# A change to a kernel

A Trainium2 kernel in raw Bass. Each change is traced through the code before it is run; then its result is given, and at the end why.

## The inputs

From the reference program:

~~~python
kernel_name = 'mk_early_fusion_d1_tok_img768_r4_c3cc66'
~~~

The reference program's inputs, by name, type and shape:

~~~text
x: float32 [8, 3, 512, 192]
txt: float32 [8, 32, 192]
L0_tok_freq_bands: float32 [6]
L0_tok_W: float32 [192, 6912]
L0_attn_w_qkv: float32 [12, 3, 192, 64]
L0_attn_w_o: float32 [768, 192]
L0_ffn_phi: float32 [4, 256, 192]
L0_ffn_w1: float32 [4, 192, 768]
L0_ffn_b1: float32 [4, 768]
L0_ffn_w2: float32 [4, 768, 192]
L0_ffn_b2: float32 [4, 192]
~~~

## The kernel

This version passes the check below. Parts that the changes do not touch are left out, as marked.

~~~python
from contextlib import ExitStack
import concourse.bass as bass
from concourse import mybir
F32 = mybir.dt.float32
F32R = mybir.dt.float32r
ACT = mybir.ActivationFunctionType
ALU = mybir.AluOpType
AXX = mybir.AxisListType.X
AXXY = mybir.AxisListType.XY
P = 128
NB, NX, NT, D = 8, 512, 32, 192
N = NX + NT
TQ = [128, 128, 128, 128, 32]
NTILE = len(TQ)
HALF = N // 2
D1 = D - P
BANDS = 6
CH = 5
# ... lines 19 to 21 left out
TWO_PI = 6.2831845
HALF_PI = 1.5707963
NH, HD = 12, 64
NP = NH // 2
NE, NS, FH = 4, 256, 768
ES = NE * NS
NM = ES // P
FM = FH // P
class Tally:
    def __init__(self, sem, per):
        self.sem, self.per = sem, per
    def start(self, eng, ahead=0):
        if self.per > ahead:
            eng.sem_inc(self.sem, self.per - ahead)
    def wait(self, eng, it, k):
        eng.wait_ge(self.sem, it * self.per + (self.per + k))
def tok_phase(nc, sem, h, aps):
    x_d, w_d, f_d, txt_d = aps
    NU = CH * 3
# ... lines 41 to 44 left out
    with ExitStack() as ctx:
        def sb(name, shape, dt=F32):
            return ctx.enter_context(nc.sbuf_tensor(name, shape, dt))
# ... lines 48 to 51 left out
        whole = sb("tok_whole", [P, 2, NX])
# ... lines 53 to 57 left out
        w_in = sem("tok_w_in")
        f_in = sem("tok_f_in")
        txt_in = sem("tok_txt_in")
        const_ok = sem("tok_const_ok")
# ... lines 62 to 131 left out
        def _(act):
# ... lines 133 to 135 left out
            with act.Fori(0, NB) as b:
                for u in range(NU):
                    c, s = u // 3, u % SLOTS
                    feat_used.wait(act, b, u - SLOTS + 1)
                    if c < CH - 1:
# ... lines 141 to 144 left out
                        act.activation(feat[:, s, 1, :, :], absturn[:, s, :, :], ACT.Sin, bias=sc[:, 2:3],
                                       scale=-TWO_PI).then_inc(feat_ok.sem, 1)
                    else:
                        abs_ok.wait(act, b, u + 1)
                        act.activation(feat[:, s, 0, :, :], turn[:, s, :, :], ACT.Sin, bias=sc[:, 1:2],
                                       scale=sc[:, 0:1]).then_inc(feat_ok.sem, 1)
# ... lines 151 to 178 left out
def rows_of(h, batch, t, c0=0, c1=D):
    rows = h[0:TQ[t], bass.ds(batch * NTILE + t, 1), c0:c1]
    return rows.rearrange("p o d -> p (o d)")
class LayerNorm:
    def __init__(self, sem, name, h, hn, stats, mv, rstd):
        self.h, self.hn, self.stats, self.mv, self.rstd = h, hn, stats, mv, rstd
# ... lines 185 to 187 left out
        self.rstd_ok = Tally(sem(name + "_rstd"), 2)
        self.hn_ok = Tally(sem(name + "_hn"), NTILE)
        self.taken = sem(name + "_taken")
    def start(self, dve, ahead):
        for s in (self.stats_ok, self.mv_ok, self.hn_ok):
            s.start(dve, s.per if ahead else 0)
    def sums(self, dve, batch, t):
        dve.bn_stats(self.stats[0:TQ[t], t, :], rows_of(self.h, batch, t)).then_inc(self.stats_ok.sem, 1)
    def moments(self, dve, it, t):
        self.stats_ok.wait(dve, it, t + 1)
        take_wait(dve, self.taken)
        dve.bn_aggr(self.mv[0:TQ[t], t, :], self.stats[0:TQ[t], t, :]).then_inc(self.mv_ok.sem, 1)
    def scale(self, pool, it):
        self.mv_ok.wait(pool, it, NTILE)
        take_wait(pool, self.taken)
        pool.tensor_scalar(self.rstd[:, 0, :], self.mv[:, :, 1], EPS, None, ALU.add).then_inc(self.rstd_ok.sem, 1)
        self.rstd_ok.wait(pool, it, 1)
        pool.tensor_tensor(self.rstd[:, 1, :], self.rstd[:, 0, :], self.rstd[:, 2, :],
                           ALU.pow).then_inc(self.rstd_ok.sem, 1)
    def apply(self, dve, it, batch, t):
        self.rstd_ok.wait(dve, it, 2)
        for c0, c1, o in self.pieces:
            last = dve.tensor_scalar(self.hn[0:TQ[t], t, o:o + c1 - c0], rows_of(self.h, batch, t, c0, c1),
                                     self.mv[0:TQ[t], t, 0:1], self.rstd[0:TQ[t], 1, t:t + 1],
                                     ALU.subtract, ALU.mult)
        last.then_inc(self.hn_ok.sem, 1)
    def whole(self, dve, it, batch):
        for t in range(NTILE):
            self.sums(dve, batch, t)
        for t in range(NTILE):
            self.moments(dve, it, t)
        for t in range(NTILE):
            self.apply(dve, it, batch, t)
def ahead(it):
    return isinstance(it, int)
def take_wait(eng, taken):
    eng.sem_inc(taken, 1)
# ... lines 225 to 252 left out
def swapped(steps, first, second):
    out, at = [], None
    for s in steps:
# ... lines 256 to 258 left out
        else:
            out.append(s)
            at = len(out) - 1 if s[0] == second else None
    return out
def attn_phase(nc, sem, h, aps):
# ... lines 264 to 272 left out
    NSLOT, NBANK = len(slot_of), len(bank_of)
    with ExitStack() as ctx:
        def sb(name, shape, dt=F32):
            return ctx.enter_context(nc.sbuf_tensor(name, shape, dt))
        def ps(name, shape):
            return ctx.enter_context(nc.psum_tensor(name, shape, F32))
        ident = sb("at_ident", [P, P])
        hn = sb("at_hn", [P, NTILE, 2 * P])
# ... lines 281 to 283 left out
        x0h, x0l, x1s = (sb(n, [P, N], F32R) for n in ("at_x0h", "at_x0l", "at_x1s"))
        w0h, w0l, w1h = (sb(n, [P, W3], F32R) for n in ("at_w0h", "at_w0l", "at_w1h"))
# ... lines 286 to 290 left out
        q_s = sb("at_q_s", [P, 2, 2, N], F32R)
# ... lines 292 to 297 left out
        slots = [ps(f"at_slot{i}", [P, 2, 512]) for i in range(2)]
# ... lines 299 to 301 left out
        w_in = [sem(f"at_w_in{i}") for i in range(3)]
        ident_ok = sem("at_ident_ok")
        w_hi, w_lo, w_sent = sem("at_w_hi"), sem("at_w_lo"), sem("at_const")
        ln = LayerNorm(sem, "at_ln", h, hn, stats, mv, rstd)
# ... lines 306 to 309 left out
        tr_h, tr_l = Tally(sem("at_tr_h"), 2), Tally(sem("at_tr_l"), 2)
        v_h, v_l = Tally(sem("at_v_h"), NTILE), Tally(sem("at_v_l"), NTILE)
        proj_h, proj_l = Tally(sem("at_proj_h"), NH), Tally(sem("at_proj_l"), NH)
        stacked = [Tally(sem(f"at_stacked{i}"), NP // 2 * 128) for i in range(2)]
# ... lines 314 to 319 left out
        taken = sem("at_taken")
        pro_full = sem("at_pro_full")
# ... lines 322 to 326 left out
        def full_wait(eng, it, step):
            if ahead(it):
                eng.wait_ge(pro_full, PRO.index(step) + 1)
            else:
                slot_full.wait(eng, it, slot_of[step] + 1)
# ... lines 332 to 342 left out
        def wait_slot_free(eng, b, k):
# ... lines 344 to 346 left out
            unit = slot_users[(k - back) % NSLOT]
            kind = unit[0]
            tally, count = {
# ... lines 350 to 354 left out
            tally.wait(eng, b, count - (tally.per if k < back else 0))
        def wait_bank_free(eng, b, k):
            prev = (k - 2) % NBANK
            unit = list(bank_of)[prev]
            if unit[0] == "T":
                ptr_l.wait(eng, b, unit[1] * 6 + unit[2] + 1 - (ptr_l.per if k < 2 else 0))
            else:
                added.wait(eng, b, 2 * unit[1] + 2 - (added.per if k < 2 else 0))
        @block.sync
        def _(sp):
            stacked[0].start(sp, 128)
            stacked[1].start(sp)
            sp.dma_start(stage[:, 0:W3], w0_d).then_inc(w_in[0], 16)
            sp.dma_start(stage[:, W3:2 * W3], w1_d).then_inc(w_in[1], 16)
            sp.wait_ge(w_lo, 2)
            sp.dma_start(stage[:, 0:NH * D], wo_d).then_inc(w_in[2], 16)
            def stack(it, p):
                s = stacked[p % 2].sem
                a, z = slice(0, HD), slice(HD, P)
                proj_l.wait(sp, it, qk_index[("QK", p, 0)] + 1)
                for dst, src in ((q_s[a, p % 2, 0], qk_h[a, 0]), (q_s[z, p % 2, 0], q_l[a]),
                                 (q_s[z, p % 2, 1], qk_h[z, 0]), (q_s[a, p % 2, 1], q_l[z])):
                    sp.dma_start(dst.bitcast(F32), src.bitcast(F32)).then_inc(s, 16)
                proj_h.wait(sp, it, qk_index[("QK", p, 1)] + 1)
                for dst, src in ((k_s[a, p % 2, 0], qk_h[a, 1]), (k_s[z, p % 2, 0], qk_h[a, 1]),
                                 (k_s[z, p % 2, 1], qk_h[z, 1]), (k_s[a, p % 2, 1], qk_h[z, 1])):
                    sp.dma_start(dst.bitcast(F32), src.bitcast(F32)).then_inc(s, 16)
            stack(-1, 0)
            with sp.Fori(0, NB) as b:
                for p in [*range(1, NP), 0]:
                    stack(b, p)
        @block.gpsimd
        def _(pool):
            ln.rstd_ok.start(pool, 2)
            pool.memset(ident[:, :], 0.0).then_inc(ident_ok, 1)
            pool.memset(rstd[:, :, :], -0.5).then_inc(ident_ok, 1)
            pool.memset(mv[:, :, :], 1.0).then_inc(ident_ok, 1)
            pool.memset(rowsum[:, :, :], 1.0).then_inc(ident_ok, 1)
            pool.wait_ge(ident_ok, 4)
            pool.affine_select(out=ident[:, :], in_=ident[:, :], compare_op=ALU.not_equal, fill=1.0, base=0,
                               pattern=[[-1, P]], channel_multiplier=1).then_inc(ident_ok, 1)
            ln.scale(pool, -1)
            with pool.Fori(0, NB) as b:
                ln.scale(pool, b)
        @block.scalar
        def _(act):
            for s in (v_h, exp_ok, ptr_h, out_h):
                s.start(act)
            tr_h.start(act, 2)
            proj_h.start(act, 2)
            act.wait_ge(w_in[0], 16)
            act.activation(w0h[:, :], stage[:, 0:W3], ACT.Copy).then_inc(w_hi, 1)
            act.wait_ge(w_in[1], 16)
            act.activation(w1h[:, :], stage[:, W3:2 * W3], ACT.Copy).then_inc(w_hi, 1)
            act.wait_ge(w_in[2], 16)
            act.activation(woh[:, :, :].rearrange("p h d -> p (h d)"), stage[:, 0:NH * D],
                           ACT.Copy).then_inc(w_hi, 1)
            act.wait_ge(ident_ok, 5)
            act.wait_ge(w_lo, 3)
            def run(order, b):
                for step in order:
                    kind = step[0]
                    if kind == "TR":
                        full_wait(act, b, step)
                        src = slots[slot_of[step] % 2][:, :, :].rearrange("p a n -> p (a n)")[:, 0:N]
                        act.activation((x1s if step[1] else x0h)[:, :], src, ACT.Copy).then_inc(tr_h.sem, 1)
                    elif kind == "V":
                        t = step[1]
                        v_full.wait(act, b, t + 1)
                        for a in range(2):
                            src = v_halves(t)[a][0:TQ[t], 0:6 * HD].rearrange("p (h n) -> p h n", n=HD)
                            last = act.activation(v_s[0:TQ[t], t, 6 * a:6 * a + 6, 0:HD], src, ACT.Copy)
                        last.then_inc(v_h.sem, 1)
                    elif kind == "QK":
                        p, m = step[1:]
                        full_wait(act, b, step)
                        if not ahead(b):
                            stacked[pair_before(p) % 2].wait(act, b, stack_count(pair_before(p)))
                        act.activation(qk_h[:, m, :].rearrange("p (a n) -> p a n", a=2), slot_view(slot_of[step], P, HALF),
                                       ACT.Copy, scale=(0.125 if m == 0 else 1.0)).then_inc(proj_h.sem, 1)
# ... lines 435 to 447 left out
                    elif kind == "PV" and step[2] == NTILE - 1:
                        o_full.wait(act, b, step[1] + 1)
                        act.activation(o_h[:, :].rearrange("p (a n) -> p a n", a=2), o_ps[:, :, 0:HALF],
                                       ACT.Copy).then_inc(out_h.sem, 1)
# ... lines 452 to 455 left out
        def _(dve):
# ... lines 457 to 461 left out
            dve.wait_ge(w_hi, 1)
            dve.tensor_tensor(w0l[:, :], stage[:, 0:W3], w0h[:, :].bitcast(F32), ALU.subtract).then_inc(w_lo, 1)
            dve.wait_ge(w_hi, 2)
            dve.tensor_tensor(w1l[:, :], stage[0:D1, W3:2 * W3], w1h[0:D1, :].bitcast(F32),
                              ALU.subtract).then_inc(w_lo, 1)
            dve.wait_ge(w_hi, 3)
            dve.tensor_tensor(wol[:, :, :].rearrange("p h d -> p (h d)"), stage[:, 0:NH * D],
                              woh[:, :, :].rearrange("p h d -> p (h d)").bitcast(F32),
                              ALU.subtract).then_inc(w_lo, 1)
            dve.wait_ge(ident_ok, 5)
            def run(order, b):
                for step in order:
                    kind = step[0]
                    if kind in ("LS", "LM", "LA"):
                        following = (b + 1) % NB
# ... lines 477 to 482 left out
                    if kind == "TR":
                        m = step[1]
                        src = slots[slot_of[step] % 2][:, :, :].rearrange("p a n -> p (a n)")
                        tr_h.wait(dve, b, m + 1)
                        if m == 0:
                            dve.tensor_tensor(x0l[:, :], src[:, 0:N], x0h[:, :].bitcast(F32),
                                              ALU.subtract).then_inc(tr_l.sem, 1)
                        else:
                            dve.tensor_tensor(x1s[D1:P, :], src[D1:P, 0:N], x1s[D1:P, :].bitcast(F32),
                                              ALU.subtract).then_inc(tr_l.sem, 1)
                    elif kind == "V":
                        t = step[1]
                        v_h.wait(dve, b, t + 1)
                        for a in range(2):
                            src = v_halves(t)[a][0:TQ[t], 0:6 * HD].rearrange("p (h n) -> p h n", n=HD)
# ... lines 498 to 501 left out
                    elif kind == "QK":
                        p, m = step[1:]
                        proj_h.wait(dve, b, qk_index[step] + 1)
                        low = (k_l[:, p % 2, :] if m else q_l[:, :]).rearrange("p (a n) -> p a n", a=2)
                        dve.scalar_tensor_tensor(low, slot_view(slot_of[step], P, HALF), (1.0 if m else 0.125),
                                                 qk_h[:, m, :].rearrange("p (a n) -> p a n", a=2).bitcast(F32),
                                                 ALU.mult, ALU.subtract).then_inc(proj_l.sem, 1)
                    elif kind == "S":
                        n, i = step[1:]
                        tq = TQ[i]
                        full_wait(dve, b, step)
# ... lines 513 to 524 left out
                    elif kind == "PV" and step[2] == NTILE - 1:
                        out_h.wait(dve, b, step[1] + 1)
                        dve.tensor_tensor(o_l[:, :].rearrange("p (a n) -> p a n", a=2), o_ps[:, :, 0:HALF],
                                          o_h[:, :].rearrange("p (a n) -> p a n", a=2).bitcast(F32),
                                          ALU.subtract).then_inc(out_l.sem, 1)
                    elif kind == "Y":
# ... lines 531 to 533 left out
                        full_wait(dve, b, step)
                        for t, tq in enumerate(TQ):
                            if t < 4:
                                src = slots[slot_of[step] % 2][0:tq, t // 2, (t % 2) * D:(t % 2 + 1) * D]
                            else:
                                bank_full.wait(dve, b, bank_of[step] + 1)
                                src = banks[bank_of[step] % 2][0:tq, 0:D]
                            row = rows_of(h, b, t)
# ... lines 542 to 549 left out
        def _(pe):
            for s in (slot_full, bank_full, o_full, v_full):
                s.start(pe)
            pe.wait_ge(w_lo, 3)
            pe.wait_ge(ident_ok, 5)
            def run(order, b):
                for step in order:
                    kind = step[0]
                    done = slot_full.sem if not ahead(b) else pro_full
                    if step in slot_of:
                        slot = slots[slot_of[step] % 2]
                        if not ahead(b):
                            wait_slot_free(pe, b, slot_of[step])
                        elif PRO.index(step) == 1:
                            tr_l.wait(pe, b, 1)
                        elif PRO.index(step) == 3:
                            proj_l.wait(pe, b, qk_index[step])
                    if kind == "TR":
                        m = step[1]
                        ln.hn_ok.wait(pe, b, NTILE)
                        take_wait(pe, taken)
                        flat = slot[:, :, :].rearrange("p a n -> p (a n)")
# ... lines 572 to 575 left out
                    elif kind == "V":
                        t = step[1]
                        if t == 0:
                            tr_l.wait(pe, b, 0)
# ... lines 580 to 585 left out
                        rows = slice(t * P, t * P + TQ[t])
                        for a in range(2):
                            cols = slice(2 * NH * HD + a * 6 * HD, 2 * NH * HD + (a + 1) * 6 * HD)
# ... lines 589 to 595 left out
                    elif kind == "QK":
                        p, m = step[1:]
                        if p == 0:
                            tr_l.wait(pe, b, 2)
                        cols = slice(m * NH * HD + p * P, m * NH * HD + (p + 1) * P)
                        for a in range(2):
                            rows = slice(a * HALF, (a + 1) * HALF)
# ... lines 603 to 608 left out
                    elif kind == "S":
                        n, i = step[1:]
                        tq, par, e = TQ[i], n // 2 % 2, n % 2
                        if i == 0 and e == 0:
                            stacked[par].wait(pe, b, stack_count(n // 2))
# ... lines 614 to 622 left out
                    elif kind == "T":
# ... lines 624 to 629 left out
                        take_wait(pe, taken)
# ... lines 631 to 641 left out
                    elif kind == "PV":
# ... lines 643 to 648 left out
                        for a in range(2):
                            q = slice(a * HALF, (a + 1) * HALF)
# ... lines 651 to 654 left out
                        if t == NTILE - 1:
                            last.then_inc(o_full.sem, 1)
                    elif kind == "Y":
                        n = step[1]
                        out_l.wait(pe, b, n + 1)
                        for t, tq in enumerate(TQ):
                            if t < 4:
                                dst = slot[0:tq, t // 2, (t % 2) * D:(t % 2 + 1) * D]
                            else:
                                wait_bank_free(pe, b, bank_of[step])
                                dst = banks[bank_of[step] % 2][0:tq, 0:D]
                            rows = slice(t * P, t * P + tq)
                            for j, (lhs, rhs) in enumerate(((o_h, woh), (o_l, woh), (o_h, wol))):
                                last = pe.matmul(dst, lhs[:, rows], rhs[:, n, :], start=(j == 0), stop=(j == 2))
                            if t == 3:
                                last.then_inc(done, 1)
                        last.then_inc(bank_full.sem, 1)
# ... lines 672 to 718 stand in the diff
        rc_ok = Tally(sem("ff_rc_ok"), 1)
        maxd = Tally(sem("ff_maxd"), NM)
        disp_exp = Tally(sem("ff_disp_exp"), NM)
        rd_ok = Tally(sem("ff_rd_ok"), NM)
# ... lines 723 to 729 stand in the diff
        sent = Tally(sem("ff_sent"), 32)
        block = ctx.enter_context(nc.Block())
        def normalise(dve, b, m):
            disp_exp.wait(dve, b, m + 1)
            dve.reciprocal(rd[:, m:m + 1], sumd[:, m:m + 1]).then_inc(rd_ok.sem, 1)
            rd_ok.wait(dve, b, m + 1)
# ... lines 736 to 783 stand in the diff
            pool.memset(sumc[:, :], 1.0).then_inc(const_ok, 1)
# ... lines 785 to 805 stand in the diff
                        maxd.wait(act, b, m + 1)
                        act.activation(disp[:, m, :], slot(u)[:, 0:N], ACT.Exp, bias=nmd[:, m:m + 1],
                                       accum_out=sumd[:, m:m + 1]).then_inc(disp_exp.sem, 1)
                    elif kind == "DT":
# ... lines 810 to 815 stand in the diff
                        ms = range(4) if part == 0 else range(4, FM)
                        for m in ms:
                            last = act.activation(hid[:, e % 2, m, :], slot(u)[:, (m - ms[0]) * NS:(m - ms[0] + 1) * NS],
                                                  ACT.Gelu_apprx_tanh, bias=b1[:, e * FM + m:e * FM + m + 1])
# ... lines 820 to 845 stand in the diff
                        dve.tensor_reduce(nmd[:, m:m + 1], slot(u)[:, 0:N], AXX, ALU.max,
# ... lines 847 to 862 stand in the diff
                        for st in range(2):
                            last = dve.tensor_tensor(y[:, 2 * e + st, :], slot(u)[:, st * D:(st + 1) * D],
                                                     b2[:, e, :], ALU.add)
                        last.then_inc(y_ok.sem, 1)
                    elif kind == "O":
                        t, tq = u[1], TQ[u[1]]
# ... lines 869 to 912 stand in the diff
                        for t, tq in enumerate(TQ):
                            last = pe.transpose(out[:, t * P:t * P + tq], comb[0:tq, t, u[1] * P:(u[1] + 1) * P],
# ... lines 915 to 943 stand in the diff
                        for st in range(2):
                            for m in range(FM):
                                last = pe.matmul(out[:, st * D:(st + 1) * D], hid[:, e % 2, m, st * P:(st + 1) * P],
                                                 w2[:, e, m, :], start=(m == 0), stop=(m == FM - 1))
# ... lines 948 to 956 stand in the diff
                        phi0_d, phi1_d, w1a_d, w1b_d, b1_d, w2_d, b2_d, out_d):
    with ExitStack() as ctx:
        def sem(name):
            return ctx.enter_context(nc.semaphore(name))
        h = ctx.enter_context(nc.sbuf_tensor("h", [P, NB * NTILE, D], F32))
        tok_phase(nc, sem, h, (x_d, wtok_d, f_d, txt_d))
        attn_phase(nc, sem, h, (w0_d, w1_d, wo_d))
        ffn_phase(nc, sem, h, (phi0_d, phi1_d, w1a_d, w1b_d, b1_d, w2_d, b2_d, out_d))
def laid_out(x, txt, freq, w_tok, w_qkv, w_o, phi, w1, b1, w2, b2):
    import numpy as np
    c = np.ascontiguousarray
    xt = x.reshape(NB, NX, 3 * D).transpose(0, 2, 1)
    full = (CH - 1) * P
    x_l = np.concatenate([xt[:, :full].reshape(NB, CH - 1, P, NX),
                          np.concatenate([xt[:, full:], xt[:, full:]], 1)[:, None]], 1)
    wt = w_tok.reshape(D, 3 * D, 2, BANDS).transpose(2, 3, 1, 0)
    units = [wt[kind, 2 * jp + jj, ch * P:(ch + 1) * P]
             for ch in range(CH - 1) for jp in range(3) for kind in range(2) for jj in range(2)]
    units += [np.concatenate([wt[0, j, full:], wt[1, j, full:]]) for j in range(BANDS)]
    qkv = w_qkv.transpose(2, 1, 0, 3).reshape(D, 3 * NH * HD)
    wo = w_o.reshape(NH, HD, D).transpose(1, 0, 2).reshape(HD, NH * D)
    phi_t = phi.reshape(ES, D).T
    w1_t = w1.transpose(1, 0, 2).reshape(D, NE * FH)
    return {
# ... lines 981 to 987 stand in the diff
    }
def kernel(x, txt, L0_tok_freq_bands, L0_tok_W, L0_attn_w_qkv, L0_attn_w_o, L0_ffn_phi, L0_ffn_w1,
           L0_ffn_b1, L0_ffn_w2, L0_ffn_b2):
    import numpy as np
    import concourse.bacc as bacc
    from concourse.bass_utils import run_bass_kernel_spmd
    given = [np.asarray(a) for a in (x, txt, L0_tok_freq_bands, L0_tok_W, L0_attn_w_qkv, L0_attn_w_o, L0_ffn_phi,
                                     L0_ffn_w1, L0_ffn_b1, L0_ffn_w2, L0_ffn_b2)]
    nc = bacc.Bacc("TRN2", target_bir_lowering=False, num_devices=1)
    arrays, args = {}, []
    for name, a in laid_out(*given).items():
        arrays[f"in_{name}_dram"] = a
        args.append(nc.dram_tensor(f"in_{name}_dram", a.shape, mybir.dt.from_np(a.dtype), kind="ExternalInput").ap())
    args.append(nc.dram_tensor("out_0_dram", (NB, N, D), F32, kind="ExternalOutput").ap())
    early_fusion_kernel(nc, *args)
    r = run_bass_kernel_spmd(nc, [arrays], core_ids=[0])
    return r.results[0]["out_0_dram"]
~~~

## The check

Each version is built for the chip and then run in the instruction-level simulator with its race detector on. The run must end, and the outputs must be finite and agree with the reference within bounds. A version can fail by a data race, a semaphore race, a deadlock, NaN or inf, wrong values, a read of memory that it has not written, or a refusal by the build. The simulator fills memory that was never written with NaN and refuses most reads of bytes that still belong to an earlier tile. The race detector takes semaphore waits and drains, with what follows from them, as order. Queue order serves between TensorE's matmuls and transposes, except in the row-tile case below; on another engine it does not order a compute instruction's write after an earlier compute instruction's read, whatever the distance. It also counts as data races, when nothing orders them, two engines on one PSUM bank and 32-partition quadrant, reads included; two matmuls from different row tiles of one tiling mode into one bank and quadrant; and two Pool instructions in which different Q7 cores both read or both write the same 16 partitions, the cores being counted from each operand's start partition. A wait on an engine's compute instruction covers its earlier compute instructions. Most reads of SBUF or PSUM bytes last written under another tensor's name are refused, padding included.

## Change 1, to the kernel above

~~~diff
--- before.py
+++ after.py
@@ -672,47 +672,62 @@
             run(PRO, -1)
             with pe.Fori(0, NB) as b:
                 run(steps, b)
+def ffn_order():
+    order = [("L", t) for t in range(NTILE)] + [("LT", m) for m in range(NM)]
+    order += [("CT", 0), ("CT", 1)] + [("DT", t) for t in range(NTILE)] + [("CT", m) for m in (2, 3, 4)]
+    order += [("SL", 0), ("SL", 1)] + [("CT", m) for m in (5, 6, 7)]
+    for e in range(NE):
+        order += [("H", e, 0), ("H", e, 1)] + ([("Y", e - 1)] if e else [])
+    return order + [("TR", 0), ("TR", 1), ("Y", NE - 1)] + [("O", t) for t in range(NTILE)]
 def ffn_phase(nc, sem, h, aps):
     phi0_d, phi1_d, w1a_d, w1b_d, b1_d, w2_d, b2_d, out_d = aps
-    order = [("TR", 0), ("TR", 1)] + [("L", t) for t in range(NTILE)] + [("LT", m) for m in range(NM)]
-    order += [("CT", m) for m in range(NM)] + [("DT", t) for t in range(NTILE)] + [("SL", 0), ("SL", 1)]
-    order += [("H", 0, 0), ("H", 0, 1)]
-    for e in range(1, NE):
-        order += [("H", e, 0), ("H", e, 1), ("Y", e - 1)]
-    order += [("Y", NE - 1)] + [("O", t) for t in range(NTILE)]
+    order = ffn_order()
     NU = len(order)
     at = {u: i for i, u in enumerate(order)}
-    NSLOTS = 4
+    place = {}
+    for u in order:
+        if u[0] == "CT" and u[1] < 2:
+            place[u] = u[1]
+        elif u[0] == "DT":
+            place[u] = 2 + u[1] % 2
+        else:
+            place[u] = (place[order[at[u] - 1]] + 1) % 4 if at[u] else 0
     with ExitStack() as ctx:
         def sb(name, shape, dt=F32):
             return ctx.enter_context(nc.sbuf_tensor(name, shape, dt))
         ident = sb("ff_ident", [P, P])
-        hn = sb("ff_hn", [P, NTILE, D])
+        hn = sb("ff_hn", [P, NTILE, 2 * P])
         stats = sb("ff_stats", [P, NTILE, 6])
         mv = sb("ff_mv", [P, NTILE, 2])
         rstd = sb("ff_rstd", [P, 3, NTILE])
-        phi0, phi1 = sb("ff_phi0", [P, ES]), sb("ff_phi1", [D1, ES])
-        w1a, w1b = sb("ff_w1a", [P, NE, FH]), sb("ff_w1b", [D1, NE, FH])
+        phi0h, phi0l, phi1s = (sb(n, [P, ES], F32R) for n in ("ff_phi0h", "ff_phi0l", "ff_phi1s"))
+        w0h, w0l, w1s = (sb(n, [P, NE, FH], F32R) for n in ("ff_w0h", "ff_w0l", "ff_w1s"))
+        x0h, x0l, x1h = (sb(n, [P, N], F32R) for n in ("ff_x0h", "ff_x0l", "ff_x1h"))
+        x1l = sb("ff_x1l", [D1, N], F32R)
+        s0h, s0l, s1h = (sb(n, [P, ES], F32R) for n in ("ff_s0h", "ff_s0l", "ff_s1h"))
+        s1l = sb("ff_s1l", [D1, ES], F32R)
         b1, b2 = sb("ff_b1", [P, NE * FM]), sb("ff_b2", [P, NE, D])
         w2 = sb("ff_w2", [P, NE, FM, D])
-        x0, x1 = sb("ff_x0", [P, N]), sb("ff_x1", [D1, N])
         logit = sb("ff_logit", [P, NTILE, ES])
         comb = sb("ff_comb", [P, NTILE, ES])
         disp = sb("ff_disp", [P, NM, N])
-        comb_t = sb("ff_comb_t", [P, NM, N])
-        s0, s1 = sb("ff_s0", [P, ES]), sb("ff_s1", [D1, ES])
         hid = sb("ff_hid", [P, 2, FM, NS])
         y = sb("ff_y", [P, NM, D])
-        fin = sb("ff_fin", [P, NTILE, D])
         nmc, sumc, rc = (sb(n, [P, NTILE]) for n in ("ff_nmc", "ff_sumc", "ff_rc"))
         nmd, sumd, rd = (sb(n, [P, NM]) for n in ("ff_nmd", "ff_sumd", "ff_rd"))
-        slots = [ctx.enter_context(nc.psum_tensor(f"ff_slot{i}", [P, 1024], F32)) for i in range(NSLOTS)]
-        w_in = sem("ff_w_in")
+        slots = [ctx.enter_context(nc.psum_tensor(f"ff_slot{i}", [P, 1024], F32)) for i in range(4)]
+        stage_a = logit[:, :, :].rearrange("p t n -> p (t n)")
+        stage_b = comb[:, :, :].rearrange("p t n -> p (t n)")
+        stage_phi0, stage_phi1 = stage_a[:, 0:ES], stage_a[:, ES:2 * ES]
+        stage_w0, stage_w1 = stage_a[:, 2 * ES:2 * ES + NE * FH], stage_b[:, 0:NE * FH]
+        phi_in, w1_in, w2_in, b_in = (sem(n) for n in ("ff_phi_in", "ff_w1_in", "ff_w2_in", "ff_b_in"))
+        w_hi, w_lo = sem("ff_w_hi"), sem("ff_w_lo")
         const_ok = sem("ff_const")
         taken = sem("ff_taken")
+        pro_full = sem("ff_pro_full")
         ln = LayerNorm(sem, "ff_ln", h, hn, stats, mv, rstd)
         full = Tally(sem("ff_full"), NU)
-        tr_out = Tally(sem("ff_tr_out"), 2)
+        tr_h, tr_l = Tally(sem("ff_tr_h"), 2), Tally(sem("ff_tr_l"), 2)
         maxc = Tally(sem("ff_maxc"), NTILE)
         logit_out = Tally(sem("ff_logit_out"), NTILE)
         comb_ok = Tally(sem("ff_comb_ok"), NTILE)
@@ -723,7 +738,7 @@
         disp_ok = Tally(sem("ff_disp_ok"), NM)
         ct_out = Tally(sem("ff_ct_out"), NM)
         dt_out = Tally(sem("ff_dt_out"), NTILE)
-        sl_out = Tally(sem("ff_sl_out"), 2)
+        sl_h, sl_l = Tally(sem("ff_sl_h"), 2), Tally(sem("ff_sl_l"), 2)
         hid_ok = Tally(sem("ff_hid_ok"), 2 * NE)
         y_ok = Tally(sem("ff_y_ok"), NE)
         fin_ok = Tally(sem("ff_fin_ok"), NTILE)
@@ -736,48 +751,62 @@
             dve.tensor_scalar(disp[:, m, :], disp[:, m, :], rd[:, m:m + 1], None, ALU.mult).then_inc(disp_ok.sem, 1)
         def released(u):
             return {
-                "TR": lambda: (tr_out, u[1] + 1),
-                "L": lambda: (logit_out, u[1] + 1),
+                "TR": lambda: (tr_l, u[1] + 1),
+                "L": lambda: (comb_ok, u[1] + 1),
                 "LT": lambda: (disp_exp, u[1] + 1),
                 "CT": lambda: (ct_out, u[1] + 1),
                 "DT": lambda: (dt_out, u[1] + 1),
-                "SL": lambda: (sl_out, u[1] + 1),
+                "SL": lambda: (sl_l, u[1] + 1),
                 "H": lambda: (hid_ok, 2 * u[1] + u[2] + 1),
                 "Y": lambda: (y_ok, u[1] + 1),
                 "O": lambda: (fin_ok, u[1] + 1),
             }[u[0]]()
         def slot(u):
-            return slots[at[u] % NSLOTS]
-        def slot_free(eng, b, u):
+            return slots[place[u]]
+        def full_wait(eng, it, u):
+            if ahead(it):
+                eng.wait_ge(pro_full, u[1] + 1)
+            else:
+                full.wait(eng, it, at[u] + 1)
+        def slot_free(pe, b, u):
+            if ahead(b):
+                return
             k, back = at[u], 1
-            while (k - back) % NU % NSLOTS != k % NSLOTS:
+            while place[order[(k - back) % NU]] != place[u]:
                 back += 1
             unit = order[(k - back) % NU]
-            if (u[0], unit[0]) in (("L", "TR"), ("LT", "L"), ("SL", "DT"), ("H", "SL"), ("Y", "H"), ("O", "Y")):
+            if (u[0], unit[0]) in (("SL", "DT"), ("H", "SL"), ("Y", "H"), ("CT", "L")) or (
+                    unit == ("Y", NE - 1)):
                 return
             tally, count = released(unit)
-            tally.wait(eng, b, count - (tally.per if k < back else 0))
+            tally.wait(pe, b, count - (tally.per if k < back else 0))
+        def parts_of(e, m):
+            ms, ss = slice(m * P, (m + 1) * P), slice(e * NS, (e + 1) * NS)
+            return ((w0h[:, e, ms], s0h[:, ss]), (w0l[:, e, ms], s0h[:, ss]), (w0h[:, e, ms], s0l[:, ss]),
+                    (w1s[:, e, ms], s1h[:, ss]), (w1s[0:D1, e, ms], s1l[:, ss]))
         @block.sync
         def _(sp):
+            sp.dma_start(stage_phi0, phi0_d).then_inc(phi_in, 16)
+            sp.dma_start(stage_phi1, phi1_d).then_inc(phi_in, 16)
+            sp.dma_start(stage_w0, w1a_d).then_inc(w1_in, 16)
+            sp.dma_start(stage_w1, w1b_d).then_inc(w1_in, 16)
+            sp.dma_start(b1[:, :], b1_d).then_inc(b_in, 16)
+            sp.dma_start(b2[:, :, :].rearrange("p e d -> p (e d)"), b2_d).then_inc(b_in, 16)
+            sp.dma_start(w2[:, :, :, :].rearrange("p e m d -> p (e m d)"), w2_d).then_inc(w2_in, 16)
             sent.start(sp)
-            for dst, src in ((phi0, phi0_d), (phi1, phi1_d), (w1a, w1a_d), (w1b, w1b_d), (b1, b1_d),
-                             (b2, b2_d), (w2, w2_d)):
-                flat = dst[:]
-                if len(dst.shape) == 3:
-                    flat = dst[:, :, :].rearrange("p a b -> p (a b)")
-                elif len(dst.shape) == 4:
-                    flat = dst[:, :, :, :].rearrange("p a b c -> p (a b c)")
-                sp.dma_start(flat, src).then_inc(w_in, 16)
             with sp.Fori(0, NB) as b:
                 main = out_d[bass.ds(b, 1), 0:NX, :].rearrange("o (t p) d -> p (o t) d", p=P)
                 tail = out_d[bass.ds(b, 1), NX:N, :].rearrange("o n d -> (o n) d")
+                rows = h[:, bass.ds(b * NTILE, NTILE - 1), :]
+                last = rows_of(h, b, NTILE - 1)
                 fin_ok.wait(sp, b, NTILE)
-                sp.dma_start(main, fin[:, 0:4, :]).then_inc(sent.sem, 16)
-                sp.dma_start(tail, fin[0:NT, 4, :]).then_inc(sent.sem, 16)
+                take_wait(sp, taken)
+                sp.dma_start(main, rows).then_inc(sent.sem, 16)
+                sp.dma_start(tail, last).then_inc(sent.sem, 16)
             sp.wait_ge(sent.sem, (NB + 1) * 32)
         @block.gpsimd
         def _(pool):
-            ln.rstd_ok.start(pool)
+            ln.rstd_ok.start(pool, 2)
             pool.memset(ident[:, :], 0.0).then_inc(const_ok, 1)
             pool.memset(rstd[:, :, :], -0.5).then_inc(const_ok, 1)
             pool.memset(mv[:, :, :], 1.0).then_inc(const_ok, 1)
@@ -785,21 +814,37 @@
             pool.wait_ge(const_ok, 4)
             pool.affine_select(out=ident[:, :], in_=ident[:, :], compare_op=ALU.not_equal, fill=1.0, base=0,
                                pattern=[[-1, P]], channel_multiplier=1).then_inc(const_ok, 1)
+            ln.scale(pool, -1)
             with pool.Fori(0, NB) as b:
                 ln.scale(pool, b)
         @block.scalar
         def _(act):
-            for s in (comb_ok, disp_exp, dt_out, hid_ok):
+            for s in (logit_out, comb_ok, disp_exp, dt_out, sl_h, hid_ok):
                 s.start(act)
-            act.wait_ge(const_ok, 5)
-            act.wait_ge(w_in, 7 * 16)
+            tr_h.start(act, 2)
+            act.wait_ge(phi_in, 32)
+            act.activation(phi0h[:, :], stage_phi0, ACT.Copy).then_inc(w_hi, 1)
+            act.activation(phi1s[:, :], stage_phi1, ACT.Copy).then_inc(w_hi, 1)
+            act.wait_ge(w1_in, 32)
+            act.activation(w0h[:, :, :].rearrange("p e m -> p (e m)"), stage_w0, ACT.Copy).then_inc(w_hi, 1)
+            act.activation(w1s[:, :, :].rearrange("p e m -> p (e m)"), stage_w1, ACT.Copy).then_inc(w_hi, 1)
+            def high(b, u):
+                full_wait(act, b, u)
+                act.activation((x1h if u[1] else x0h)[:, :], slot(u)[:, 0:N], ACT.Copy).then_inc(tr_h.sem, 1)
+            high(-1, ("TR", 0))
+            high(-1, ("TR", 1))
+            act.wait_ge(w_lo, 4)
+            act.wait_ge(b_in, 32)
             with act.Fori(0, NB) as b:
                 for u in order:
                     kind = u[0]
-                    if kind == "L":
+                    if kind == "TR":
+                        high(b, u)
+                    elif kind == "L":
                         t, tq = u[1], TQ[u[1]]
-                        logit_out.wait(act, b, t + 1)
-                        act.activation(comb[0:tq, t, :], logit[0:tq, t, :], ACT.Exp, bias=nmc[0:tq, t:t + 1],
+                        maxc.wait(act, b, t + 1)
+                        act.activation(logit[0:tq, t, :], slot(u)[0:tq, :], ACT.Copy).then_inc(logit_out.sem, 1)
+                        act.activation(comb[0:tq, t, :], slot(u)[0:tq, :], ACT.Exp, bias=nmc[0:tq, t:t + 1],
                                        accum_out=sumc[0:tq, t:t + 1]).then_inc(comb_ok.sem, 1)
                     elif kind == "LT":
                         m = u[1]
@@ -810,6 +855,9 @@
                         t, tq = u[1], TQ[u[1]]
                         full.wait(act, b, at[u] + 1)
                         act.activation(logit[0:tq, t, :], slot(u)[0:tq, :], ACT.Copy).then_inc(dt_out.sem, 1)
+                    elif kind == "SL":
+                        full.wait(act, b, at[u] + 1)
+                        act.activation((s1h if u[1] else s0h)[:, :], slot(u)[:, :], ACT.Copy).then_inc(sl_h.sem, 1)
                     elif kind == "H":
                         e, part = u[1:]
                         full.wait(act, b, at[u] + 1)
@@ -820,26 +868,42 @@
                         last.then_inc(hid_ok.sem, 1)
         @block.vector
         def _(dve):
-            ln.start(dve, False)
-            for s in (tr_out, maxc, logit_out, rc_ok, maxd, rd_ok, disp_ok, ct_out,
-                      sl_out, y_ok, fin_ok):
+            ln.start(dve, True)
+            for s in (maxc, rc_ok, maxd, rd_ok, disp_ok, ct_out, sl_l, y_ok, fin_ok):
                 s.start(dve)
+            tr_l.start(dve, 2)
             dve.wait_ge(const_ok, 5)
-            dve.wait_ge(w_in, 7 * 16)
+            ln.whole(dve, -1, 0)
+            dve.wait_ge(w_hi, 2)
+            dve.tensor_tensor(phi0l[:, :], stage_phi0, phi0h[:, :].bitcast(F32), ALU.subtract).then_inc(w_lo, 1)
+            dve.tensor_tensor(phi1s[D1:P, :], stage_phi1[D1:P], phi1s[D1:P, :].bitcast(F32),
+                              ALU.subtract).then_inc(w_lo, 1)
+            dve.wait_ge(w_hi, 4)
+            dve.tensor_tensor(w0l[:, :, :].rearrange("p e m -> p (e m)"), stage_w0,
+                              w0h[:, :, :].rearrange("p e m -> p (e m)").bitcast(F32), ALU.subtract).then_inc(w_lo, 1)
+            dve.tensor_tensor(w1s[D1:P, :, :].rearrange("p e m -> p (e m)"), stage_w1[D1:P],
+                              w1s[D1:P, :, :].rearrange("p e m -> p (e m)").bitcast(F32),
+                              ALU.subtract).then_inc(w_lo, 1)
+            def low(b, u):
+                dst, hi = ((x0l, x0h), (x1l, x1h))[u[1]]
+                rows = dst.shape[0]
+                tr_h.wait(dve, b, u[1] + 1)
+                dve.tensor_tensor(dst[:, :], slot(u)[0:rows, 0:N], hi[0:rows, :].bitcast(F32),
+                                  ALU.subtract).then_inc(tr_l.sem, 1)
+            low(-1, ("TR", 0))
+            low(-1, ("TR", 1))
+            dve.wait_ge(b_in, 32)
             with dve.Fori(0, NB) as b:
-                ln.whole(dve, b, b)
+                following = (b + 1) % NB
                 for u in order:
                     kind = u[0]
                     if kind == "TR":
-                        full.wait(dve, b, at[u] + 1)
-                        dst = x1[:, :] if u[1] else x0[:, :]
-                        dve.tensor_copy(dst, slot(u)[0:dst.shape[0], 0:N]).then_inc(tr_out.sem, 1)
+                        low(b, u)
                     elif kind == "L":
                         t, tq = u[1], TQ[u[1]]
                         full.wait(dve, b, at[u] + 1)
                         dve.tensor_reduce(nmc[0:tq, t:t + 1], slot(u)[0:tq, :], AXX, ALU.max,
                                           negate=True).then_inc(maxc.sem, 1)
-                        dve.tensor_copy(logit[0:tq, t, :], slot(u)[0:tq, :]).then_inc(logit_out.sem, 1)
                     elif kind == "LT":
                         m = u[1]
                         full.wait(dve, b, at[u] + 1)
@@ -847,16 +911,23 @@
                                           negate=True).then_inc(maxd.sem, 1)
                         if m >= 1:
                             normalise(dve, b, m - 1)
+                        if m == NM - 1:
+                            normalise(dve, b, m)
                     elif kind == "CT":
                         m = u[1]
-                        if m == 0:
-                            normalise(dve, b, NM - 1)
+                        if m >= 2:
+                            full.wait(dve, b, at[u] + 1)
+                            dve.tensor_copy(disp[:, m, :], slot(u)[:, 0:N]).then_inc(ct_out.sem, 1)
+                    elif kind == "DT" and u[1] == NTILE - 1:
                         full.wait(dve, b, at[u] + 1)
-                        dve.tensor_copy(comb_t[:, m, :], slot(u)[:, 0:N]).then_inc(ct_out.sem, 1)
+                        for m in range(2):
+                            dve.tensor_copy(disp[:, m, :], slot(("CT", m))[:, 0:N]).then_inc(ct_out.sem, 1)
                     elif kind == "SL":
-                        full.wait(dve, b, at[u] + 1)
-                        dst = s1[:, :] if u[1] else s0[:, :]
-                        dve.tensor_copy(dst, slot(u)[0:dst.shape[0], :]).then_inc(sl_out.sem, 1)
+                        dst, hi = ((s0l, s0h), (s1l, s1h))[u[1]]
+                        rows = dst.shape[0]
+                        sl_h.wait(dve, b, u[1] + 1)
+                        dve.tensor_tensor(dst[:, :], slot(u)[0:rows, :], hi[0:rows, :].bitcast(F32),
+                                          ALU.subtract).then_inc(sl_l.sem, 1)
                     elif kind == "Y":
                         e = u[1]
                         full.wait(dve, b, at[u] + 1)
@@ -869,44 +940,74 @@
                         if t == 0:
                             comb_ok.wait(dve, b, NTILE)
                             dve.reciprocal(rc[:, :], sumc[:, :]).then_inc(rc_ok.sem, 1)
-                            sent.wait(dve, b, 0)
                             rc_ok.wait(dve, b, 1)
                         full.wait(dve, b, at[u] + 1)
                         row = rows_of(h, b, t)
-                        dve.scalar_tensor_tensor(fin[0:tq, t, :], slot(u)[0:tq, 0:D], rc[0:tq, t:t + 1], row,
+                        dve.scalar_tensor_tensor(row, slot(u)[0:tq, 0:D], rc[0:tq, t:t + 1], row,
                                                  ALU.mult, ALU.add).then_inc(fin_ok.sem, 1)
+                    elif kind == "H" and u[2] == 1 and u[1] < 3:
+                        for t in range(NTILE):
+                            if u[1] == 0:
+                                ln.sums(dve, following, t)
+                            elif u[1] == 1:
+                                ln.moments(dve, b, t)
+                            else:
+                                ln.apply(dve, b, following, t)
         @block.tensor
         def _(pe):
             full.start(pe)
             pe.wait_ge(const_ok, 5)
-            pe.wait_ge(w_in, 7 * 16)
+            def product(out, parts):
+                for i, (a, z) in enumerate(parts):
+                    last = pe.matmul(out, a, z, start=(i == 0), stop=(i == len(parts) - 1))
+                return last
+            def transposes(b, u):
+                m, out = u[1], slot(u)
+                ln.hn_ok.wait(pe, b, NTILE)
+                take_wait(pe, taken)
+                for t, tq in enumerate(TQ):
+                    last = pe.transpose(out[:, t * P:t * P + tq], hn[0:tq, t, m * P:(m + 1) * P], ident[0:tq, 0:tq])
+                return last
+            def logit_transposes(u, tiles):
+                for t in tiles:
+                    last = pe.transpose(slot(u)[:, t * P:t * P + TQ[t]], logit[0:TQ[t], t, u[1] * P:(u[1] + 1) * P],
+                                        ident[0:TQ[t], 0:TQ[t]])
+                return last
+            for m in range(2):
+                transposes(-1, ("TR", m)).then_inc(pro_full, 1)
+            pe.wait_ge(w_lo, 4)
+            pe.wait_ge(w2_in, 16)
             with pe.Fori(0, NB) as b:
                 for u in order:
                     kind = u[0]
+                    out = slot(u)
                     slot_free(pe, b, u)
-                    out = slot(u)
                     if kind == "TR":
-                        m = u[1]
-                        ln.hn_ok.wait(pe, b, NTILE)
-                        take_wait(pe, taken)
-                        for t, tq in enumerate(TQ):
-                            w = P if m == 0 else D1
-                            last = pe.transpose(out[0:w, t * P:t * P + tq], hn[0:tq, t, m * P:m * P + w],
-                                                ident[0:tq, 0:tq])
+                        last = transposes(b, u)
                     elif kind == "L":
                         t, tq = u[1], TQ[u[1]]
-                        tr_out.wait(pe, b, 2)
+                        ts = slice(t * P, t * P + tq)
+                        tr_h.wait(pe, b, 0)
+                        tr_l.wait(pe, b, 0)
                         for a in range(2):
-                            cols = slice(a * 512, (a + 1) * 512)
-                            pe.matmul(out[0:tq, cols], x0[:, t * P:t * P + tq], phi0[:, cols], start=True, stop=False)
-                            last = pe.matmul(out[0:tq, cols], x1[:, t * P:t * P + tq], phi1[:, cols],
-                                             start=False, stop=True)
+                            cs = slice(a * 512, (a + 1) * 512)
+                            last = product(out[0:tq, cs], (
+                                (x0h[:, ts], phi0h[:, cs]), (x0h[:, ts], phi0l[:, cs]), (x0l[:, ts], phi0h[:, cs]),
+                                (x1h[:, ts], phi1s[:, cs]), (x1l[:, ts], phi1s[0:D1, cs])))
+                    elif kind == "LT" and u[1] > 1:
+                        last = logit_transposes(u, range(NTILE))
+                    elif kind == "LT" and u[1] == 0:
+                        logit_out.wait(pe, b, NTILE - 1)
+                        take_wait(pe, taken)
+                        logit_transposes(u, range(NTILE - 1))
+                        continue
                     elif kind == "LT":
+                        take_wait(pe, taken)
+                        logit_transposes(u, range(NTILE - 1))
                         logit_out.wait(pe, b, NTILE)
                         take_wait(pe, taken)
-                        for t, tq in enumerate(TQ):
-                            last = pe.transpose(out[:, t * P:t * P + tq], logit[0:tq, t, u[1] * P:(u[1] + 1) * P],
-                                                ident[0:tq, 0:tq])
+                        logit_transposes(("LT", 0), [NTILE - 1]).then_inc(full.sem, 1)
+                        last = logit_transposes(u, [NTILE - 1])
                     elif kind == "CT":
                         comb_ok.wait(pe, b, NTILE)
                         take_wait(pe, taken)
@@ -915,29 +1016,26 @@
                                                 ident[0:tq, 0:tq])
                     elif kind == "DT":
                         t, tq = u[1], TQ[u[1]]
-                        disp_ok.wait(pe, b, NM)
-                        take_wait(pe, taken)
                         for m in range(NM):
+                            if t == 0:
+                                disp_ok.wait(pe, b, m + 1)
+                            if m == 0 or t == 0:
+                                take_wait(pe, taken)
                             last = pe.transpose(out[0:tq, m * P:(m + 1) * P], disp[:, m, t * P:t * P + tq],
                                                 ident[:, :])
                     elif kind == "SL":
-                        w = D1 if u[1] else P
                         dt_out.wait(pe, b, NTILE)
                         for a in range(2):
                             cols = slice(a * 512, (a + 1) * 512)
                             for t, tq in enumerate(TQ):
-                                last = pe.matmul(out[0:w, cols], hn[0:tq, t, u[1] * P:u[1] * P + w],
+                                last = pe.matmul(out[:, cols], hn[0:tq, t, u[1] * P:(u[1] + 1) * P],
                                                  logit[0:tq, t, cols], start=(t == 0), stop=(t == NTILE - 1))
                     elif kind == "H":
                         e, part = u[1:]
-                        sl_out.wait(pe, b, 2)
+                        sl_l.wait(pe, b, 2)
                         ms = range(4) if part == 0 else range(4, FM)
                         for m in ms:
-                            dst = out[:, (m - ms[0]) * NS:(m - ms[0] + 1) * NS]
-                            pe.matmul(dst, w1a[:, e, m * P:(m + 1) * P], s0[:, e * NS:(e + 1) * NS],
-                                      start=True, stop=False)
-                            last = pe.matmul(dst, w1b[:, e, m * P:(m + 1) * P], s1[:, e * NS:(e + 1) * NS],
-                                             start=False, stop=True)
+                            last = product(out[:, (m - ms[0]) * NS:(m - ms[0] + 1) * NS], parts_of(e, m))
                     elif kind == "Y":
                         e = u[1]
                         hid_ok.wait(pe, b, 2 * e + 2)
@@ -948,9 +1046,12 @@
                     elif kind == "O":
                         t, tq = u[1], TQ[u[1]]
                         ct_out.wait(pe, b, NM)
-                        y_ok.wait(pe, b, NE)
+                        if t > 0:
+                            y_ok.wait(pe, b, NE)
                         for m in range(NM):
-                            last = pe.matmul(out[0:tq, 0:D], comb_t[:, m, t * P:t * P + tq], y[:, m, :],
+                            if t == 0 and m == NM - 2:
+                                y_ok.wait(pe, b, NE)
+                            last = pe.matmul(out[0:tq, 0:D], disp[:, m, t * P:t * P + tq], y[:, m, :],
                                              start=(m == 0), stop=(m == NM - 1))
                     last.then_inc(full.sem, 1)
 def early_fusion_kernel(nc, x_d, txt_d, f_d, wtok_d, w0_d, w1_d, wo_d,
@@ -981,7 +1082,8 @@
         "x": c(x_l), "txt": c(txt), "freq": c(np.broadcast_to(freq, (P, BANDS))),
         "w_tok": c(np.stack(units, 1).reshape(P, NKU * D)),
         "w_qkv0": c(qkv[:P]), "w_qkv1": c(np.concatenate([qkv[P:], qkv[P:]])), "w_o": c(np.concatenate([wo, wo])),
-        "phi0": c(phi_t[:P]), "phi1": c(phi_t[P:]), "w1a": c(w1_t[:P]), "w1b": c(w1_t[P:]),
+        "phi0": c(phi_t[:P]), "phi1": c(np.concatenate([phi_t[P:], phi_t[P:]])),
+        "w1a": c(w1_t[:P]), "w1b": c(np.concatenate([w1_t[P:], w1_t[P:]])),
         "b1": c(b1.reshape(NE * FM, P).T),
         "w2": c(w2.reshape(NE, FM, P, D).transpose(2, 0, 1, 3).reshape(P, NE * FM * D)),
         "b2": c(np.broadcast_to(b2.reshape(1, NE * D), (P, NE * D))),
~~~

### Trace

1. Hunks in order.
- `ffn_order`, `place`: new unit order with TR at the end and a TR prologue. Slots come from `place`.
- Buffers: `hn` widens to `2 * P`. F32R hi/lo tiles are new. `comb_t` and `fin` go. Staging aliases `logit` and `comb`. New semaphores: `phi_in`, `w1_in`, `w2_in`, `b_in`, `w_hi`, `w_lo`, `pro_full`, `tr_h/l`, `sl_h/l`.
- `released`, `slot_free`: L frees on `comb_ok`; the skip list changes.
- SP: split loads; stores from `h`.
- Pool: `rstd_ok` starts ahead, `scale(-1)`.
- ACT: hi copies, L reads PSUM twice, SL copy. `act.wait_ge(const_ok, 5)` is removed.
- DVE: lo parts, LayerNorm one batch ahead, CT copies into `disp`, O writes `h`.
- PE: five-part products, split LT0/LT1, finer waits.
- Host: `phi1`, `w1b` doubled to 128 rows.

2. Placement (NU=47). L0-4: 0,1,2,3,0. LT0-7: 1,2,3,0,1,2,3,0. CT0=0, CT1=1. DT0-4: 2,3,2,3,2. CT2=3, CT3=0, CT4=1, SL0=2, SL1=3, CT5=0, CT6=1, CT7=2. H00=3, H01=0, H10=1, H11=2, Y0=3, H20=0, H21=1, Y1=2, H30=3, H31=0, Y2=1, TR0=2, TR1=3, Y3=0. O0-4: 1,2,3,0,1.

3. SBUF, fp32 words per partition. `h` 7680, `ident` 128, `hn` 1280, `stats`/`mv`/`rstd` 55, phi 3072, w 9216, x 2176, s 4096, `b1`+`b2` 792, `w2` 4608, `logit`+`comb` 10240, `disp` 4352, `hid` 3072, `y` 1536, small tiles 39. Total 52341 words = 209364 B. The Trainium skill, SBUF — State Buffer, gives about 208 KiB usable, 212992 B. About 3.6 KB is spare, more than 32-byte rounding of some 34 tiles takes. `stage_w0` ends at 5120, the exact size of `logit`. PSUM stays at 8 banks.

4. Skipped slot waits.
- CT0 after LT7 waits `disp_exp` 8; CT1 after LT4 waits too.
- SL0 after DT4 is skipped; `dt_out.wait(pe, b, NTILE)` closes it. SL1 follows CT2 and waits `ct_out` 3.
- H00 after SL1: `sl_l.wait(pe, b, 2)`, and `sl_l` follows `sl_h`.
- Y0 after H00, Y1 after H11, Y2 after H21, Y3 after H31: `hid_ok` 2e+2 = 2, 4, 6, 8 reaches the needed 1, 4, 6, 8.
- O3 after Y3: `y_ok.wait(pe, b, NE)` for t>0.
- L0 follows O3 of b-1, L1 follows O4, L2 O1, L3 O2: `fin_ok` counts minus 5. For b=0, L2 and L3 overwrite the prologue TR slots 2 and 3 behind `tr_l.wait(pe, b, 0)` = 2, which both prologue `low` calls produce.

5. `ct_out` order: CT0 and CT1 are copied at DT4, then CT2..7, so the counts match m+1. Does the copy into `disp[:, m]` overrun the DT reads? `full.wait(dve, b, at[DT4]+1)` covers them, and later CT waits come after. CT3 on slot 0 waits `ct_out` 1, reachable once DT4 is done. No cycle. `full` counting: LT0 does `continue`, and LT1 increments twice, first on LT0's tail. 47 per trip holds.

6. Two engines on one bank. L: ACT waits `maxc`, so DVE's reduce is finished. TR: `low` waits `tr_h`. SL: DVE waits `sl_h`. LT1's early transposes in slot 2 follow L2, and the slot wait is `comb_ok` 3. LT0's tail into slot 1, bank 1, lands before anyone reads it, since DVE waits for `full`.

7. Staging reuse. ACT writes `logit` and `comb` only after `act.wait_ge(w_lo, 4)`, which follows `w_hi` 4, so both readers are done. `comb` columns 3072..5119 are written by L3/L4 exps, and CT reads only `0:tq` rows of each tile.

8. LayerNorm ahead. `ln.start(dve, True)` adds 0, and `wait(it=-1, k)` needs k. Sums at H01, moments at H11 wait `stats_ok` 5b+5+t+1. Who orders the `stats` write after the earlier `bn_aggr` read? Apply waits `rstd_ok`, which follows `mv_ok` 5. `mv` rewrite versus apply reads and the Pool read: DVE waits on `full` for PE work that followed `hn_ok`. `hn` rewrite at H21 versus SL reads and TR reads: `sl_h` follows `full` for SL1. Pool's `rstd` rewrite follows `mv_ok`, itself after those waits. Widened `hn`: columns 192..255 depend on `pieces`, whose lines are left out. Attention builds the same class on a `2 * P` tile, and step 10 uses the doubled rows.

9. The `h` store. O writes batch b rows, and SP waits `fin_ok` 5. In trip 7, `following` = 0, so sums and apply read batch 0 rows of `h`. The last write was O of trip 0, followed by `fin_ok` waits on PE and `full` on DVE. The DMA only reads them too. In trip b, the apply reads batch b+1, and O writes it a trip later, behind `hn_ok`, PE and `full`. Dropping `sent.wait` is safe, since no batch is rewritten.

10. Values. `phi1s` holds hi in rows 0:64 and lo in rows 64:128. `x1h` with doubled columns gives hi·hi + hi·lo, and `x1l` × `phi1s[0:D1]` adds lo·hi. H has the same form with `s1h`. The in-place `phi1s[D1:P]` inputs both start at partition 64. `low` takes one PSUM input.

11. x and s rewrite. `high` in trip b overwrites `x0h` after `full` at TR, later than the L matmuls. DVE's earlier read of `x0h` is covered by PE's `tr_l.wait(pe, b, 0)`. `s0h` is covered through `sl_l.wait(pe, b, 2)` of the prior trip.

12. Removed ACT wait on `const_ok`. `sumc` is memset by Pool and written by the ACT accumulator. ACT waits `pro_full`, and PE waited `const_ok` 5 first. Covered.

13. Small tiles. `nmc[t]` rewrite at L(t): PE waited `comb_ok` 5 in CT of the prior trip. `sumc` rewrite versus the reciprocal: `maxc` comes later on DVE. `disp` exp write at LT versus O reads of b-1: `maxd` follows `full`. `logit` write at DT versus LT reads: `full`. L write versus SL reads: `maxc` follows `full`. `y` rewrite: `full`. O0 reads `y[0..5]` early: TR0 waited `y_ok` 2, and O0's slot (Y2) waits `y_ok` 3, so experts 0..2 are in; m=6 waits 4. `hid` rewrite at H20 follows Y0 in PE order. `b1` and `b2` sit behind `b_in` 32, and `w2` behind `w2_in`.

14. Semaphore waits. `phi_in`, `w1_in` and `b_in` are waited at full 32. `sent` is waited only at its total. `w_hi` 2 and 4 and `w_lo` 4 have single producers. DVE progress: apply at H21 precedes the Y1 evacuation; TR0 waits `hn_ok` and `y_ok` 2, neither needing a later PE unit. ACT `high` at TR follows H31. No cycle.

15. Weighing. No fault was found on the printed lines. The riskiest access is the copy into `disp[:, 0:2]` at DT4, closed by `full.wait(dve, b, at[u] + 1)`. The thin SBUF margin, F32R operand rules and the unseen `pieces` remain. The forecast is a pass.

Verdict before the run: it passes the check (chance of passing: 66 in 100).

### Result

The version failed with a data race.

~~~text
RaceCondition: Single-core race (core 0)
WRITE(ff_b1) without proper synchronization with prior op WRITE(at_q_s) that updates at_stacked0 to 3344, but this WRITE only waited on at_stacked0 >= 3328. Both are SDMA packets (numbered per (queue, engine) ring, over the whole run, in the order their producers registered them): prior is packets on HWDGE queue of SP (qSPDynamicHW) engines 0,1,2,3,4,5,6,7,8,9,10,11,12,13,14,15 (#430 on engine 0); current is packets on HWDGE queue of SP (qSPDynamicHW) engines 0,1,2,3,4,5,6,7,8,9,10,11,12,13,14,15 (#442 on engine 0): the two DMAs spray these bytes over their engines differently (or the simulato [cut]
Prior Instruction I-1047 :  SP DMACopy wait:S[at_proj_l]>=R[SP_tmp_1044] out=[dt.float32@at_q_s_set:[[2176, 64], [1, 544]]] in=[dt.float32@at_qk_h_set:[[1088, 64], [1, 544]]] queue=qSPDynamicHW mode=Copy oob_is_err=True cce_op=AluOpType.bypass single_packet=False ant_dge_precooked=False  update:S[at_stacked0]+=16
Current Instruction I-4956 :  SP DMACopy out=[dt.float32@ff_b1_set:[[24, 128], [1, 24]]] in=[dt.float32@in_b1_dram_set:[[24, 128], [1, 24]]] queue=qSPDynamicHW mode=Copy oob_is_err=True cce_op=AluOpType.bypass single_packet=False ant_dge_precooked=True  update:S[ff_b_in]+=16
~~~

## Trying a fix

The message, cut near its end, sets the load of `b1` against a DMA into `q_s`. `stacked[0]` has `per` 384. It starts at 256, the prologue adds 128 and eight trips add 3072: 3456. The last `stack(b, 0)` prefetches for a ninth batch and carries 3328 to 3456. Its first DMA is the prior write, to 3344. The current write is ordered only behind 3328, so nothing printed waits for that unused prefetch. Then `sp.dma_start(b1[:, :], b1_d)` runs with no wait. Queue order does not order the writes. The change's new buffer list, from `phi0h` on, likely moved `b1` onto those bytes. SP must wait for 3456 before leaving attention: this covers all eight DMAs, reads included, and every later load, unlike a moved buffer.

~~~diff
--- before.py
+++ after.py
@@ -384,4 +384,5 @@
                 for p in [*range(1, NP), 0]:
                     stack(b, p)
+            sp.wait_ge(stacked[0].sem, (NB + 1) * stacked[0].per)
         @block.gpsimd
         def _(pool):
~~~

The new wait asks for 9 × 384 = 3456, exactly the final count, so every DMA of the last `stack` has landed before SP issues an FFN load. It cannot hang unless that `stack` hangs, since its `proj_l` and `proj_h` waits were already there. No buffer or count changes. The main risk is a second fault, hidden so far, in the rewritten FFN phase, whose slot and buffer orders look closed on the printed lines. Chance of passing: 80 in 100.

The patched version passed the check.

The run confirms that waiting for 3456 orders the spare prefetch before the FFN loads; the patched version was not run on a chip. It cures the fault. That the new buffers moved `b1` onto `q_s` rests partly on left-out allocation lines and was not tested. `stacked[1]` has no spare DMAs, so the printed code shows no second place.

## Why change 1 failed

The rule comes from the Trainium skill, DMA: Bandwidth & Descriptors: sharing a queue does not order two DMAs' writes; only a wait on the full completion count does.

The passing kernel had the same spare DMAs. Layout likely protected it (not run): in allocation order its loads ended near word 14735 past `h`, and `b1` now starts near 20023. On a chip, a late `q_s` write could overwrite `b1`.

The trace in hindsight. No step visited the boundary between `attn_phase` and `ffn_phase`. Step 7, "Staging reuse", followed the staged bytes forward only. Step 14 said "`phi_in`, `w1_in` and `b_in` are waited at full 32". That checks the readers of the loads, not the earlier writers of their destinations. Step 15 called the copy into `disp[:, 0:2]` the riskiest access and found no fault on the printed lines; the fault lay in the FFN loads, and the printed SP blocks show the missing wait.

The printed SP block of attention ends after `stack(b, p)` with no closing wait, whereas the FFN block ends on `sp.wait_ge(sent.sem, (NB + 1) * 32)`. The patched version gives attention the matching wait. The sizes in step 3, read as offsets, put the unwaited loads from `b1` to the end of `stage_w1` within words 20023 to 33615 past `h`. The exact position of `q_s` depends on allocation lines that are left out.

The sum in step 3 is one word short: 52342 words, 209368 B. The margin still holds. The trace named no fault, and the passing run shows no second one.

To carry over. When a change alters which bytes of an earlier phase a later phase reuses, count each DMA semaphore of the earlier phase to its final value and look for what orders those last DMAs before the reuse, such as a wait on that value. A look-ahead DMA on the last trip can still be writing bytes that the new phase's first accesses now touch.
